# Layer-1 attention blocks: sigmoid and residual work of one block moved into the edge loop of the next, on ScalarE and VectorE

A Trainium2 kernel in raw Bass, reviewed for correctness before it was run.

## The reference

~~~python
import numpy as np
import jax
import jax.numpy as jnp
def _softmax(x, axis=-1):
    return jax.nn.softmax(x, axis=axis)
def _gelu(x):
    return jax.nn.gelu(x, approximate=True)
def _silu(x):
    return jax.nn.silu(x)
def _sigmoid(x):
    return jax.nn.sigmoid(x)
def _layernorm(x, axis=-1, eps=1e-05):
    m = jnp.mean(x, axis=axis, keepdims=True)
    v = jnp.var(x, axis=axis, keepdims=True)
    return (x - m) / jnp.sqrt(v + eps)
def _scatter_add(tgt, idx, src, axis=0):
    return tgt.at[idx].add(src)
def _segment_sum(src, seg, n):
    return jax.ops.segment_sum(src, seg, n)
kernel_name = 'mk_adj_resnorm_d4_adj_r2_275dcd'
def setup_inputs(seed: int=0):
    np.random.seed(seed)
    _w = jnp.asarray
    def _rec_inputs():
        import jax
        import jax.numpy as jnp
        _gk = jax.random.key(seed)
        x = -0.0002928 + 1 * jax.random.normal(jax.random.fold_in(_gk, 1), (2048, 256), jnp.float32)
        _w = (1.0 + jnp.arange(2048, dtype=jnp.float32)) ** (-0.5)
        _w = _w / _w.mean()
        _pij = jnp.clip(0.00195312 * _w[:, None] * _w[None, :], 0.0, 1.0)
        _a = jax.random.uniform(jax.random.fold_in(_gk, 2), (2048, 2048)) < _pij
        _af = _a.astype(jnp.float32)
        adj = _af
        return (x, adj)
    x, adj = _rec_inputs()
    def _L0_gnn_setup():
        import jax, jax.numpy as jnp
        import numpy as np
        N = 4096
        D_IN = 256
        D_OUT = 256
        NEG_BIG = -9000000000000000.0
        key = jax.random.key(seed)
        kx, ka, kw, kb, kn, ke = jax.random.split(key, 6)
        x = jax.random.normal(kx, (N, D_IN), dtype=jnp.float32)
        adj = (jax.random.uniform(ka, (N, N)) > 0.9).astype(jnp.float32)
        stdv = 1.0 / np.sqrt(D_OUT)
        weight = jax.random.uniform(kw, (D_IN, D_OUT), minval=-stdv, maxval=stdv, dtype=jnp.float32)
        bias = jax.random.uniform(kb, (D_OUT,), minval=-stdv, maxval=stdv, dtype=jnp.float32)
        node_w = jax.random.uniform(kn, (D_IN, 1), minval=-1.0, maxval=1.0, dtype=jnp.float32)
        stdv_e = 1.0 / np.sqrt(D_IN)
        edge_w = jax.random.uniform(ke, (D_IN, D_IN), minval=-stdv_e, maxval=stdv_e, dtype=jnp.float32)
        return {'x': x, 'adj': adj, 'weight': weight, 'bias': bias, 'node_w': node_w, 'edge_w': edge_w}
    _L0_gnn_all = _L0_gnn_setup()
    _L0_gnn_in = {k: v for k, v in _L0_gnn_all.items() if k in ('weight', 'bias', 'node_w', 'edge_w')}
    del _L0_gnn_all
    def _L1_gnn_setup():
        import jax, jax.numpy as jnp
        import numpy as np
        N = 3072
        D_IN = 256
        D_OUT = 256
        DENSITY = 0.005
        key = jax.random.key(seed)
        ks = jax.random.split(key, 12)
        x = jax.random.normal(ks[0], (N, D_IN), dtype=jnp.float32)
        adj_a = (jax.random.uniform(ks[1], (N, N)) < DENSITY).astype(jnp.float32)
        adj_b = (jax.random.uniform(ks[2], (N, N)) < DENSITY).astype(jnp.float32)
        W_sa = jax.random.normal(ks[3], (D_IN, D_OUT), dtype=jnp.float32) * (1.414 / np.sqrt(D_IN + D_OUT))
        a_sa = jax.random.normal(ks[4], (1, 2 * D_OUT), dtype=jnp.float32) * (1.414 / np.sqrt(1 + 2 * D_OUT))
        stdv = 1.0 / np.sqrt(D_OUT)
        W_gcnb = jax.random.uniform(ks[5], (D_IN, D_OUT), minval=-stdv, maxval=stdv, dtype=jnp.float32)
        b_gcnb = jax.random.uniform(ks[6], (D_OUT,), minval=-stdv, maxval=stdv, dtype=jnp.float32)
        s = 1.0 / np.sqrt(2 * D_IN)
        Wa = jax.random.uniform(ks[7], (1, 2 * D_IN), minval=-s, maxval=s, dtype=jnp.float32)
        ba = jax.random.uniform(ks[8], (1,), minval=-s, maxval=s, dtype=jnp.float32)
        Wb = jax.random.uniform(ks[9], (1, 2 * D_IN), minval=-s, maxval=s, dtype=jnp.float32)
        bb = jax.random.uniform(ks[10], (1,), minval=-s, maxval=s, dtype=jnp.float32)
        return {'x': x, 'adj_a': adj_a, 'adj_b': adj_b, 'W_sa': W_sa, 'a_sa': a_sa, 'W_gcnb': W_gcnb, 'b_gcnb': b_gcnb, 'Wa': Wa, 'ba': ba, 'Wb': Wb, 'bb': bb}
    _L1_gnn_all = _L1_gnn_setup()
    _L1_gnn_in = {k: v for k, v in _L1_gnn_all.items() if k in ('W_sa', 'a_sa', 'W_gcnb', 'b_gcnb', 'Wa', 'ba', 'Wb', 'bb')}
    del _L1_gnn_all
    def _L2_gnn_setup():
        import jax, jax.numpy as jnp
        import numpy as np
        N = 4096
        IN_F = 256
        OUT_F = 256
        key = jax.random.key(seed)
        k_x, k_adj, k_w = jax.random.split(key, 3)
        x = jax.random.normal(k_x, (N, IN_F), dtype=jnp.float32)
        adj = jax.random.uniform(k_adj, (N, N), dtype=jnp.float32)
        stdv = 1.0 / np.sqrt(OUT_F)
        weight = jax.random.uniform(k_w, (IN_F, OUT_F), dtype=jnp.float32, minval=-stdv, maxval=stdv)
        return {'x': x, 'adj': adj, 'weight': weight}
    _L2_gnn_all = _L2_gnn_setup()
    _L2_gnn_in = {k: v for k, v in _L2_gnn_all.items() if k in ('weight',)}
    del _L2_gnn_all
    def _L3_gnn_setup():
        import jax, jax.numpy as jnp
        import numpy as np
        N, NFEAT, NHID = (4096, 256, 512)
        def _gc(x, adj, W, b):
            return adj @ (x @ W) + b
        key = jax.random.key(seed)
        ks = jax.random.split(key, 8)
        def glorot(k, shape):
            bound = 1.0 / np.sqrt(shape[0])
            return jax.random.uniform(k, shape, jnp.float32, -bound, bound)
        return {'x': jax.random.normal(ks[0], (N, NFEAT), jnp.float32), 'adj': jax.random.uniform(ks[1], (N, N), jnp.float32), 'W1': glorot(ks[2], (NFEAT, NHID)), 'b1': glorot(ks[3], (NHID,)), 'W2': glorot(ks[4], (NHID, NHID)), 'b2': glorot(ks[5], (NHID,)), 'W3': glorot(ks[6], (NHID, NFEAT)), 'b3': glorot(ks[7], (NFEAT,))}
    _L3_gnn_all = _L3_gnn_setup()
    _L3_gnn_in = {k: v for k, v in _L3_gnn_all.items() if k in ('W1', 'b1', 'W2', 'b2', 'W3', 'b3')}
    del _L3_gnn_all
    return {'x': x, 'adj': adj, 'L0_gnn_weight': _L0_gnn_in['weight'], 'L0_gnn_bias': _L0_gnn_in['bias'], 'L0_gnn_node_w': _L0_gnn_in['node_w'], 'L0_gnn_edge_w': _L0_gnn_in['edge_w'], 'L1_gnn_W_sa': _L1_gnn_in['W_sa'], 'L1_gnn_a_sa': _L1_gnn_in['a_sa'], 'L1_gnn_W_gcnb': _L1_gnn_in['W_gcnb'], 'L1_gnn_b_gcnb': _L1_gnn_in['b_gcnb'], 'L1_gnn_Wa': _L1_gnn_in['Wa'], 'L1_gnn_ba': _L1_gnn_in['ba'], 'L1_gnn_Wb': _L1_gnn_in['Wb'], 'L1_gnn_bb': _L1_gnn_in['bb'], 'L2_gnn_weight': _L2_gnn_in['weight'], 'L3_gnn_W1': _L3_gnn_in['W1'], 'L3_gnn_b1': _L3_gnn_in['b1'], 'L3_gnn_W2': _L3_gnn_in['W2'], 'L3_gnn_b2': _L3_gnn_in['b2'], 'L3_gnn_W3': _L3_gnn_in['W3'], 'L3_gnn_b3': _L3_gnn_in['b3']}
def reference(x, adj, L0_gnn_weight, L0_gnn_bias, L0_gnn_node_w, L0_gnn_edge_w, L1_gnn_W_sa, L1_gnn_a_sa, L1_gnn_W_gcnb, L1_gnn_b_gcnb, L1_gnn_Wa, L1_gnn_ba, L1_gnn_Wb, L1_gnn_bb, L2_gnn_weight, L3_gnn_W1, L3_gnn_b1, L3_gnn_W2, L3_gnn_b2, L3_gnn_W3, L3_gnn_b3):
    import jax
    import jax.numpy as jnp
    def _L0_gnn_ref(x, adj, weight, bias, node_w, edge_w):
        import jax, jax.numpy as jnp
        import numpy as np
        N = 4096
        D_IN = 256
        D_OUT = 256
        NEG_BIG = -9000000000000000.0
        node_att = jax.nn.softmax(x @ node_w, axis=0)
        h = x @ edge_w
        e = h @ h.T
        e = jnp.where(adj > 0, e, NEG_BIG)
        edge_att = jax.nn.softmax(e, axis=1)
        combined_att = node_att * edge_att
        support = x @ weight
        output = adj * combined_att @ support
        return output + bias
    def _L1_gnn_ref(x, adj_a, adj_b, W_sa, a_sa, W_gcnb, b_gcnb, Wa, ba, Wb, bb):
        import jax, jax.numpy as jnp
        import numpy as np
        N = 3072
        D_IN = 256
        D_OUT = 256
        DENSITY = 0.005
        type_sum_a = adj_a @ x
        type_sum_b = adj_b @ x
        attn_a = jax.nn.sigmoid(jnp.concatenate([type_sum_a, x], axis=1) @ Wa.T + ba)
        attn_b = jax.nn.sigmoid(jnp.concatenate([type_sum_b, x], axis=1) @ Wb.T + bb)
        h = x @ W_sa
        Hd = h.shape[1]
        s_left = h @ a_sa[0, :Hd]
        s_right = h @ a_sa[0, Hd:]
        scores = s_left[:, None] + s_right[None, :]
        e = jnp.where(adj_a != 0, jnp.exp(-jax.nn.leaky_relu(scores, 0.01)), 0.0)
        attn = e / (jnp.sum(e, axis=1, keepdims=True) + 1e-05)
        x_a = attn @ h
        x_b = adj_b @ (x @ W_gcnb) + b_gcnb
        return jax.nn.sigmoid(attn_a * x_a + attn_b * x_b)
    def _L2_gnn_ref(x, adj, weight):
        import jax, jax.numpy as jnp
        import numpy as np
        N = 4096
        IN_F = 256
        OUT_F = 256
        n = adj.shape[0]
        adj_hat = adj + jnp.eye(n, dtype=adj.dtype)
        rowsum = adj_hat.sum(axis=1)
        d_inv_sqrt = jnp.power(rowsum, -0.5)
        d_inv_sqrt = jnp.where(jnp.isinf(d_inv_sqrt), 0.0, d_inv_sqrt)
        adj_norm = adj_hat * d_inv_sqrt[:, None] * d_inv_sqrt[None, :]
        support = x @ weight
        out = adj_norm @ support
        return jax.nn.relu(out)
    def _L3_gnn_ref(x, adj, W1, b1, W2, b2, W3, b3):
        import jax, jax.numpy as jnp
        import numpy as np
        N, NFEAT, NHID = (4096, 256, 512)
        def _gc(x, adj, W, b):
            return adj @ (x @ W) + b
        h = jax.nn.relu(_gc(x, adj, W1, b1))
        h = jax.nn.relu(_gc(h, adj, W2, b2))
        return _gc(h, adj, W3, b3)
    x = _layernorm(x + _L0_gnn_ref(x, adj, L0_gnn_weight, L0_gnn_bias, L0_gnn_node_w, L0_gnn_edge_w), axis=-1)
    x = _layernorm(x + _L1_gnn_ref(x, adj, adj, L1_gnn_W_sa, L1_gnn_a_sa, L1_gnn_W_gcnb, L1_gnn_b_gcnb, L1_gnn_Wa, L1_gnn_ba, L1_gnn_Wb, L1_gnn_bb), axis=-1)
    x = _layernorm(x + _L2_gnn_ref(x, adj, L2_gnn_weight), axis=-1)
    x = _layernorm(x + _L3_gnn_ref(x, adj, L3_gnn_W1, L3_gnn_b1, L3_gnn_W2, L3_gnn_b2, L3_gnn_W3, L3_gnn_b3), axis=-1)
    return x
_drawn_inputs = setup_inputs
def setup_inputs(seed=0):
    import zlib
    import numpy as np
    out = dict(_drawn_inputs(seed))
    spreads = {}
    factors = {'L0_gnn_weight': 64.0,
     'L0_gnn_node_w': 53.394,
     'L0_gnn_edge_w': 64.0,
     'L1_gnn_a_sa': 4.119,
     'L1_gnn_b_gcnb': 4.44,
     'L1_gnn_Wa': 3.806,
     'L3_gnn_b1': 3.803,
     'L3_gnn_b2': 5.655,
     'L3_gnn_b3': 3.177}
    for name, (base, spread) in spreads.items():
        noise = np.random.default_rng([zlib.crc32(name.encode()), seed]).standard_normal(out[name].shape)
        drawn = base * np.exp(spread * noise) if base else spread * noise
        out[name] = jnp.asarray(drawn.astype(out[name].dtype))
    for name, factor in factors.items():
        out[name] = (out[name] * factor).astype(out[name].dtype)
    return out
~~~

## The kernel before

This version passed the check below.

Parts that the change does not touch are left out, as marked.

~~~python
from contextlib import ExitStack
import numpy as np
import concourse.bass as bass
from concourse import mybir
F32 = mybir.dt.float32
F32R = mybir.dt.float32r
BF16 = mybir.dt.bfloat16
F16 = mybir.dt.float16
ALU = mybir.AluOpType
ACT = mybir.ActivationFunctionType
AX_X = mybir.AxisListType.X
RMAX = bass.bass_isa.ReduceOp.max
RADD = bass.bass_isa.ReduceOp.add
HI, LO = 0, 1
class Chain:
    def __init__(self, eng, sem):
        self.eng, self.sem, self.base, self.n = eng, sem, 0, 0
    def link(self, ins):
        ins.then_inc(self.sem, 1)
        self.n += 1
        self.eng.wait_ge(self.sem, self.base + self.n)
    def enter(self, i, per_round):
# ... lines 23 to 30 left out
def pause(eng, turns):
    eng.sem_inc(turns, 1)
def tile(tensor, t):
    return tensor[:, bass.ds(t, 1), :].rearrange("p a d -> p (a d)")
def build(nc, x_in, adj_in, w0_in, b0_in, node_in, edge_in, wsa_in, asa_in, wg_in, bg_in,
          wa_in, ba_in, wb_in, bb_in, wl2_in, W1_in, b1_in, W2_in, b2_in, W3_in, b3_in, out):
    N, D = x_in.shape
    HID = W1_in.shape[1]
    P = 128
    T = N // P
    KD = D // P
    KH = HID // P
    CB = 512
    B = N // CB
    TB = CB // P
    HALF = N // 2
    BIG = 9.0e15
    FAR = 1.0e38
    EPS = 1e-5
    SLOPE = 0.01
    XS = 2048.0
    TOP = 16384.0
    RE = 4
    PAIRS = T // 2
    G_BANK = (6, 7, 4, 5)
    AHEAD = 3
# ... lines 57 to 65 left out
    with ctx:
        def sb(stack, name, shape, dt=F32):
            return stack.enter_context(nc.sbuf_tensor(name, shape, dt))
        def pair(stack, name, shape, dt=F32R):
            return [sb(stack, name + n, shape, dt) for n in ("_hi", "_lo")]
        def sem(name):
            return ctx.enter_context(nc.semaphore(name))
# ... lines 73 to 105 left out
        PT = pair(main0, "PT", [P, T, P])
# ... lines 107 to 111 left out
        Z = sb(main0, "Z", [P, 2])
# ... lines 113 to 119 left out
        H = pair(lay1, "H", [P, T, D + 2])
# ... lines 121 to 160 left out
        F = sb(w3, "F", [P, T, D])
# ... lines 162 to 169 left out
        G = sb(lay23, "G", [P, T + AHEAD, HID])
        lay23.close()
        lay123.close()
        ps = ctx.enter_context(nc.psum_tensor("ps", [P, 8, CB], F32))
# ... lines 174 to 214 left out
        CREDITS = {"act": ((h_f, 2), (r_copied, 2), (relu_ready, TB)), "dve": ((h_lo, 2), (y2_ready, 2))}
# ... lines 216 to 218 left out
        def _(sp):
# ... lines 220 to 255 left out
            with sp.Fori(0, T // 2) as i:
                for u in range(2):
                    sp.wait_ge(y_normed, 3 * T + 2 * i + u + 1)
                    sp.dma_start(out[bass.ds((2 * i + u) * P, P), :], ob[:, u, :]).then_inc(o_stored[u], 16)
            for u in range(2):
                sp.wait_ge(o_stored[u], 16 * (T // 2))
        @block.gpsimd
        def _(pool):
# ... lines 264 to 282 left out
            def bias_x(t, u, before=0):
                wait_from(pool, xb_used, before + t)
                nc.gpsimd.tensor_tensor(xb[:, u, :], tile(x, t), brow[:, :], ALU.add).then_inc(xb_ready, 1)
            pool.wait_ge(w0_landed, 64)
            for c in range(B):
# ... lines 288 to 308 left out
            own.link(nc.gpsimd.tensor_tensor(dinv[:, :], deg[:, :, 0], deg[:, :, 1], ALU.add))
            own.link(nc.gpsimd.tensor_tensor(dinv[:, :], dinv[:, :], ones[:, :], ALU.add))
            nc.gpsimd.tensor_tensor(dinv[:, :], dinv[:, :], mhalf[:, :], ALU.pow).then_inc(dinv_ready, 1)
            for t in range(T):
# ... lines 313 to 359 left out
        def _(pe):
            mm = nc.tensor.matmul
            def project(to, s, cols, w, width, tiles=None):
                tiles = tiles or range(KD)
                for k in tiles:
                    for a, b in ((HI, HI), (HI, LO), (LO, HI)):
                        ins = mm(to, s[a][:, k, cols], w[b][:, k, 0:width],
                                 start=(k == 0 and (a, b) == (HI, HI)),
                                 stop=(k == tiles[-1] and a == LO))
                return ins
            pe.wait_ge(const_ready, 3)
            for n in range(P0_GROUPS):
# ... lines 372 to 380 left out
                elif n < 4 * B:
# ... lines 382 to 385 left out
                    for k in range(KD):
                        for p, q in ((HI, HI), (HI, LO), (LO, HI)):
                            ins = mm(bank(to), wes[p][:, k, o * P:(o + 1) * P], xT0[q][:, k, b * CB:(b + 1) * CB],
                                     start=(k == 0 and (p, q) == (HI, HI)), stop=(k == KD - 1 and p == LO))
                else:
                    t = n - 4 * B
                    ins = project(bank(to, D + 2), xT0, slice(t * P, (t + 1) * P), w0s, D + 2)
                ins.then_inc(p0_mm, 1)
            def scores(t, u, banks):
                pe.wait_ge(h_staged, 2 * (t + 1))
                for c in banks:
                    if c % 2 == 0:
                        wait_from(pe, e_read, 2 * (t - 1) + c // 2 + 1)
                    for k in range(KD):
                        for p, q in ((HI, HI), (HI, LO), (LO, HI)):
                            ins = mm(bank(c), hst[p][:, u, k, :], hT[q][:, k, c * CB:(c + 1) * CB],
                                     start=(k == 0 and (p, q) == (HI, HI)), stop=(k == KD - 1 and p == LO))
                    if c % 2:
                        ins.then_inc(e_mm, 1)
# ... lines 405 to 412 left out
            def weighted(t, u, between=lambda: None, after=lambda: None):
# ... lines 414 to 423 left out
                def times(g):
# ... lines 425 to 427 left out
                    for j in range(4):
                        jt = 4 * g + j
                        for part in ((HI, LO) if jt == 0 else (LO, HI)):
# ... lines 431 to 433 left out
                            else:
                                ins = mm(bank(7, D), PT[LO][:, jt, :], sup[:, jt, 0:D], start=False, stop=False,
                                         skip_group_check=True)
                    return ins
                turn(0)
                turn(1)
# ... lines 440 to 447 left out
            def round0(t, u):
                if isinstance(t, int) and t == 0:
                    scores(t, u, range(B))
                    adj_transpose(t, 0)
                    adj_transpose(t, 1)
                    return
                scores(t, u, range(B - 1))
                def between():
# ... lines 456 to 466 left out
            for n in range(P1_GROUPS):
# ... lines 468 to 482 left out
                else:
# ... lines 484 to 486 left out
                    for k in range(KD):
                        for p, q in ((HI, HI), (HI, LO), (LO, HI)):
                            ins = mm(bank(to), wlb[p][:, k, :], xT1[q][:, k, b * CB:(b + 1) * CB],
                                     start=(k == 0 and (p, q) == (HI, HI)), stop=(k == KD - 1 and p == LO))
                ins.then_inc(p1_mm, 1)
            def aggregate_tiles(layer, b, f, jts, diag=False):
                for jt in jts:
                    if jt == 0:
                        wait_from(pe, agg_lo, (layer * B + b) * KD + f - 1)
                    if f == 0 and isinstance(b, int) and b == 0:
                        pe.wait_ge(conv_lo, layer * T + jt + 1)
                    for part in (HI, LO):
                        ins = mm(bank(4 + f), x16[:, part, jt, f * P:(f + 1) * P],
                                 adjT[:, jt, bass.ds(b * CB, CB)], start=(jt == 0 and part == HI),
                                 stop=(jt == T - 1 and part == LO))
                    if diag and jt == 0:
                        if isinstance(b, int) and b == 0:
                            pe.wait_ge(conv_lo, layer * T + TB)
                        for k in range(TB):
                            for part in (HI, LO):
                                mm(ps[:, 4 + f, k * P:(k + 1) * P],
                                   tile(x16[:, part, :, f * P:(f + 1) * P], b * TB + k),
                                   identb[:, :], start=False, stop=False, skip_group_check=True)
                    if jt == T - 1:
# ... lines 511 to 513 left out
            def attend(b, pair):
                pe.wait_ge(es_lo, b * PAIRS + pair + 1)
                if pair == 0:
                    wait_from(pe, z_ready, b * TB)
                for jt in (2 * pair, 2 * pair + 1):
                    for k in range(TB):
                        for p, q in ((HI, HI), (HI, LO), (LO, HI)):
                            ins = mm(bank(k, D + 2), es[p][:, jt % RE, k * P:(k + 1) * P], H[q][:, jt, :],
                                     start=(jt == 0 and (p, q) == (HI, HI)), stop=(jt == T - 1 and p == LO))
                ins.then_inc(e_used, 1)
            def neighbours(b):
                pe.wait_ge(agg_lo, (b + 1) * KD)
                wait_from(pe, g_ev, b * TB)
                for k in range(TB):
                    project(bank(G_BANK[k], D + 2), agg, slice(k * P, (k + 1) * P), wgs, D + 2).then_inc(g_mm, 1)
            def block1(b):
                for pair in range(PAIRS):
                    jts = (2 * pair, 2 * pair + 1)
                    if pair == 0:
# ... lines 533 to 542 left out
            neighbours(0)
            block1(0)
            with pe.Fori(1, B - 1) as b:
                block1(b)
            for pair in range(PAIRS):
                attend(B - 1, pair)
            pe.drain().then_inc(l1_done, 1)
# ... lines 550 to 565 left out
            def hidden1(b):
                pe.wait_ge(agg_lo, (2 * B + b + 1) * KD)
                for o in range(KH):
                    pe.wait_ge(h_f, 2 + b * KH + o - 1)
                    for k in range(KD):
                        for p, q in ((HI, HI), (HI, LO), (LO, HI)):
                            ins = mm(bank(o % 2), W1s[p][:, k, o * P:(o + 1) * P], agg[q][:, k, :],
                                     start=(k == 0 and (p, q) == (HI, HI)), stop=(k == KD - 1 and p == LO))
                    ins.then_inc(h_mm, 1)
            def rows(b, ws, width):
                for k in range(TB):
                    n = b * TB + k
                    pe.wait_ge(r_copied, 2 + n - 1)
                    for o in range(KH):
                        if k == 0:
                            pe.wait_ge(h_lo, 2 + b * KH + o + 1)
                        for p, q in ((HI, HI), (HI, LO), (LO, HI)):
                            ins = mm(bank(2 + k % 2, width), hh[p][:, o, k * P:(k + 1) * P], ws[q][:, o, :],
                                     start=(o == 0 and (p, q) == (HI, HI)), stop=(o == KH - 1 and p == LO))
                    ins.then_inc(r_mm, 1)
            pe.wait_ge(l2_done, 4)
# ... lines 587 to 597 left out
            def hidden2(b, o):
                pe.wait_ge(h_f, 2 + (B + b - 1) * KH + o + 1)
                for jt in range(T):
                    for part in (HI, LO):
                        ins = mm(bank(4 + o), g16(jt, part, o * P, P), adjT[:, jt, bass.ds(b * CB, CB)],
                                 start=(jt == 0 and part == HI), stop=(jt == T - 1 and part == LO))
                ins.then_inc(h_mm, 1)
            for jt in range(T):
                pe.wait_ge(c3_lo, jt + 1)
                for o in range(KH):
                    for part in (HI, LO):
                        ins = mm(bank(4 + o), g16(jt, part, o * P, P), adjT[:, jt, 0:CB],
                                 start=(jt == 0 and part == HI), stop=(jt == T - 1 and part == LO))
                    if jt == T - 1:
                        ins.then_inc(h_mm, 1)
# ... lines 613 to 620 left out
            def out3(t, u):
                wait_from(pe, o3_read, t - 1)
                for jt in range(T):
                    if isinstance(t, int) and t == 0:
                        pe.wait_ge(c3_lo, T + jt + 1)
                    ins = mm(bank(u), adjT[:, jt, bass.ds(t * P, P)], f16[:, jt, :], start=(jt == 0),
# ... lines 627 to 634 left out
        def _(act):
            own = Chain(act, act_own)
            for s, n in CREDITS["act"]:
                act.sem_inc(s, n)
            run = nc.scalar.activation
            for n in range(P0_GROUPS):
                act.wait_ge(p0_mm, n + 1)
                b, f, t = n // KD % B, n % KD, n - 4 * B
                to = (xT0[HI][:, f, b * CB:(b + 1) * CB] if n < 2 * B else
                      hT[HI][:, f, b * CB:(b + 1) * CB] if n < 4 * B else sup[:, t, 0:D])
                run(to, bank(4 + n % 4, CB if n < 4 * B else D), ACT.Copy).then_inc(p0_hi, 1)
            def cast(t):
                for k in range(2):
                    act.wait_ge(adj_landed[k], 16 * (t + 1))
                    wait_from(act, adj_tr, 2 * (t - 1) + k + 1)
                    wait_from(act, fill_ready, t)
                    run(adjb[:, k * HALF:(k + 1) * HALF], adjf[:, k, :], ACT.Copy,
                        accum_out=tile(deg, t)[:, k:k + 1]).then_inc(adj_cast, 1)
            def pt_high(t, g):
                act.wait_ge(pt_tr, t * TB + g + 1)
                run(PT[HI][:, 4 * g:4 * g + 4, :], bank(4 + g % 2).rearrange("p (a b) -> p a b", b=P), ACT.Copy) \
                    .then_inc(pt_hi, 1)
            def round0(t, u, more=True):
                if not (isinstance(t, int) and t == 0):
                    for g in range(4):
                        pt_high(t - 1, g)
                act.wait_ge(e_maxed, t + 1)
                wait_from(act, pv_read, t - 1)
                run(em[:, u, :], em[:, u, :], ACT.Exp, bias=negm[:, u:u + 1], accum_out=Z[:, u:u + 1]) \
                    .then_inc(exp_done, 1)
                act.wait_ge(adj_tr, 2 * t + 2)
                run(adjT[:, T // 2:T, bass.ds(t * P, P)],
                    ps[:, 6, :].bitcast(BF16).rearrange("p (a b) -> p a b", b=P), ACT.Copy).then_inc(adj_ev[1], 1)
                if more:
                    cast(t + 1)
            cast(0)
            act.wait_ge(node_neg, 1)
            run(nl[:, :], nl[:, :], ACT.Exp, bias=nst[:, 2:3], accum_out=nst[:, 3:4]).then_inc(node_exp, 1)
            round0(0, 0)
            round0(1, 1)
            with act.Fori(1, T // 2 - 1) as i:
                for u in range(2):
                    round0(2 * i + u, u)
            round0(T - 2, 0)
            round0(T - 1, 1, more=False)
            for g in range(4):
                pt_high(T - 1, g)
            act.drain().then_inc(l0_done, 1)
            act.wait_ge(l0_done, 4)
            for n in range(P1_GROUPS):
                act.wait_ge(p1_mm, n + 1)
                b, f, t = n // KD, n % KD, n - 2 * B
                if n < 2 * B:
                    run(xT1[HI][:, f, b * CB:(b + 1) * CB], bank(n % 4), ACT.Copy).then_inc(p1_hi, 1)
                elif n < P1_SPLITS:
                    own.link(run(vj[:, t, :], ps[:, n % 4, D:D + 1], ACT.Exp, scale=-SLOPE))
                    run(H[HI][:, t, 0:D], bank(n % 4, D), ACT.Copy, scale=vj[:, t, :]).then_inc(p1_hi, 1)
                else:
                    b = n - P1_SPLITS
                    run(slrow[:, b * CB:(b + 1) * CB], bank(n % 4), ACT.Copy).then_inc(p1_hi, 1)
            run(H[HI][:, :, D:D + 1], vj[:, :, :], ACT.Copy).then_inc(H_ready, 1)
            act.wait_ge(ex_ready, 1)
            run(wi[:, :], ex[:, :, 1], ACT.Exp, scale=SLOPE).then_inc(w_exp, 1)
            def agg_high(layer, b, f):
                act.wait_ge(agg_mm, (layer * B + b) * KD + f + 1)
                run(agg[HI][:, f, :], bank(4 + f), ACT.Copy, scale=1.0 / XS).then_inc(agg_hi, 1)
            def edge_exp(b, pair):
                n, s = b * PAIRS + pair, slice(2 * pair % RE, 2 * pair % RE + 2)
                act.wait_ge(tm_ready, 2 * (n + 1))
                wait_from(act, e_used, n + 1 - RE // 2)
                run(es[HI][:, s, :], tm[:, s, :], ACT.Exp, scale=SLOPE - 1.0)
                wait_from(act, es_lo, n + 1 - RE // 2)
                run(ef[:, s, :], tm[:, s, :], ACT.Exp, scale=SLOPE - 1.0).then_inc(ef_ready, 1)
            def gates(b):
                act.wait_ge(g_ev, (b + 1) * TB)
                run(gate[:, :, :], gate[:, :, :], ACT.Tanh, scale=0.5).then_inc(gate_tanh, 1)
            def gated(b):
                act.wait_ge(gate_ready, b + 1)
                for k in range(TB):
                    run(g4[:, k, :], g4[:, k, :], ACT.Copy, scale=gate[:, k, 1:2]).then_inc(gated_ready, 1)
            def sigmoids(b):
                for k in range(TB):
                    m = b * TB + k
                    act.wait_ge(z_ready, m + 1)
                    own.link(run(z[:, k, :], z[:, k, :], ACT.Tanh, scale=0.5))
                    act.wait_ge(y_normed, T + m - 1)
                    run(y[:, k % 2, :], z[:, k, :], ACT.Copy, scale=0.5, bias=0.5).then_inc(sig_ready, 1)
            def block1(b):
                for pair in range(PAIRS):
                    if pair > 0:
                        edge_exp(b, pair)
                    if pair == 0:
                        gates(b)
                    if pair == 1:
                        gated(b)
                for f in range(KD):
                    agg_high(0, b + 1, f)
                edge_exp(b + 1, 0)
                sigmoids(b)
            act.wait_ge(p1_lo, P1_SPLITS)
            edge_exp(0, 0)
            for f in range(KD):
                agg_high(0, 0, f)
            block1(0)
            with act.Fori(1, B - 1) as b:
                own.enter(b - 1, TB)
                block1(b)
            own.leave(B - 2)
            gates(B - 1)
            edge_exp(B - 1, 1)
            gated(B - 1)
            for pair in range(2, PAIRS):
                edge_exp(B - 1, pair)
            sigmoids(B - 1)
            act.drain().then_inc(l1_done, 1)
            act.wait_ge(l1_done, 4)
            act.wait_ge(dsc_ready, 1)
            for t in range(T):
                run(x16[:, HI, t, :], x[:, t, :], ACT.Copy, scale=dsc[:, t:t + 1]).then_inc(conv_hi, 1)
            def relu2(b):
                for k in range(TB):
                    n = b * TB + k
                    act.wait_ge(o2_mm, n + 1)
                    act.wait_ge(y2_ready, 2 + n - 1)
                    run(xb[:, k % 2, :], bank(k, D), ACT.Relu, scale=dinv[:, bass.ds(n, 1)]).then_inc(relu_ready, 1)
            agg_high(1, 0, 0)
            with act.Fori(1, B) as b:
                agg_high(1, b - 1, 1)
                relu2(b - 1)
                agg_high(1, b, 0)
            agg_high(1, B - 1, 1)
            relu2(B - 1)
            act.drain().then_inc(l2_done, 1)
            act.wait_ge(l2_done, 4)
            for t in range(T):
                run(x16[:, HI, t, :], x[:, t, :], ACT.Copy, scale=XS).then_inc(conv_hi, 1)
            act.wait_ge(wh_landed, 80)
            def hidden(b, o, frm, bias, scale):
                n = b * KH + o
                act.wait_ge(h_mm, n + 1)
                run(hh[HI][:, o, :], bank(frm), ACT.Relu, bias=bias[:, o:o + 1], scale=scale)
                act.wait_ge(h_lo, 2 + n - 1)
                run(hf[:, o % 2, :], bank(frm), ACT.Relu, bias=bias[:, o:o + 1], scale=scale).then_inc(h_f, 1)
            def rows(b, to, first, width):
                for k in range(TB):
                    act.wait_ge(r_mm, b * TB + k + 1)
                    run(tile(to, b * TB + k + first), bank(2 + k % 2, width), ACT.Copy).then_inc(r_copied, 1)
            def mid(b):
                for o in range(KH):
                    hidden(b, o, o % 2, b1c, 1.0)
                rows(b, G, AHEAD, HID)
            agg_high(2, 0, 0)
            with act.Fori(1, B) as b:
                agg_high(2, b - 1, 1)
                mid(b - 1)
                agg_high(2, b, 0)
            agg_high(2, B - 1, 1)
            mid(B - 1)
            act.drain().then_inc(h1_done, 1)
            act.wait_ge(scale_ready, 1)
            for t in range(T):
                wait_from(act, c3_lo, t - AHEAD + 1)
                run(g16(t, HI), G[:, t + AHEAD, :], ACT.Copy, scale=g1[:, 2:3]).then_inc(c3_hi, 1)
            act.wait_ge(h1_done, 4)
            for o in range(KH):
# ... lines 800 to 807 left out
            for t in range(T):
                run(f16[:, t, 0:D], F[:, t, :], ACT.Copy, scale=g1[:, 2:3]).then_inc(c3_hi, 1)
        @block.vector
        def _(dve):
            own = Chain(dve, dve_own)
            for s, n in CREDITS["dve"]:
                dve.sem_inc(s, n)
            tt, stt, ts = nc.vector.tensor_tensor, nc.vector.scalar_tensor_tensor, nc.vector.tensor_scalar
            def split(full, parts):
                own.link(nc.vector.tensor_copy(parts[HI][:, :, :], full))
                own.link(tt(parts[LO][:, :, :], full, parts[HI][:, :, :].bitcast(F32), ALU.subtract))
            def low(to, frm, high):
                return tt(to, frm, high.bitcast(F32), ALU.subtract)
            def normed(m, u, to):
                dve.wait_ge(rstd_ready, m + 1)
                ts(to, y[:, u, :], mv[:, u, 0:1], rstd[:, u, 1:2], ALU.subtract, ALU.mult).then_inc(y_normed, 1)
            def y_free(m):
                dve.wait_ge(y_normed, m - 1)
            def moments(u):
                own.link(nc.vector.bn_stats(stats[:, u, :], y[:, u, :]))
                pause(dve, turns)
# ... lines 829 to 847 left out
            def masked_max(t, u, h):
# ... lines 849 to 852 left out
                cols = slice(h * HALF, (h + 1) * HALF)
                nc.vector.tensor_tensor_reduce(out=em[:, u, cols], in0=banks, in1=fill[:, cols], scale=1.0,
                                               scalar=-3.0e38, op0=ALU.add, op1=ALU.max,
                                               accum_out=mx[:, u, h:h + 1]).then_inc(e_read, 1)
            def pt_low(t, g):
# ... lines 858 to 861 left out
            def final0(t, u):
                dve.wait_ge(exp_done, t + 1)
                own.link(ts(rowf[:, u, 0:1], negm[:, u:u + 1], BIG / 2, nl[:, bass.ds(t, 1)], ALU.is_lt, ALU.mult))
                own.link(nc.vector.reciprocal(rowf[:, u, 1:2], Z[:, u:u + 1]))
                own.link(tt(rowf[:, u, 2:3], rowf[:, u, 0:1], rowf[:, u, 1:2], ALU.mult))
                dve.wait_ge(pv_mm, t + 1)
                dve.wait_ge(xb_ready, t + 1)
                stt(y[:, u, :], bank(7, D), rowf[:, u, 2:3], xb[:, u, :], ALU.mult, ALU.add).then_inc(xb_used, 1)
                dve.wait_ge(xb_used, t + 1)
                stt(y[:, u, :], ps[:, 7, D:2 * D], rowf[:, u, 2:3], y[:, u, :], ALU.mult, ALU.add) \
                    .then_inc(pv_read, 1)
                dve.wait_ge(pv_read, t + 1)
                moments(u)
            def round0(t, u):
                first = isinstance(t, int) and t == 0
                if not (isinstance(t, int) and t < 2):
                    normed(t - 2, u, tile(x, t - 2))
                dve.wait_ge(adj_cast, 2 * t + 2)
                ts(fill[:, :], adjb[:, :], -1.0, BIG, ALU.add, ALU.mult).then_inc(fill_ready, 1)
                dve.wait_ge(fill_ready, t + 1)
                masked_max(t, u, 0)
                if not first:
                    pt_low(t - 1, 0)
                    pt_low(t - 1, 1)
                masked_max(t, u, 1)
                dve.wait_ge(e_read, 2 * t + 2)
                ts(negm[:, u:u + 1], mx[:, u, 0:1], mx[:, u, 1:2], -1.0, ALU.max, ALU.mult).then_inc(e_maxed, 1)
                if not first:
                    pt_low(t - 1, 2)
                dve.wait_ge(adj_tr, 2 * t + 1)
                nc.vector.tensor_copy(adjT[:, 0:T // 2, bass.ds(t * P, P)],
                                      ps[:, 6, :].bitcast(BF16).rearrange("p (a b) -> p a b", b=P)) \
                    .then_inc(adj_ev[0], 1)
                if not first:
                    pt_low(t - 1, 3)
                    final0(t - 1, 1 - u)
# ... lines 898 to 907 left out
            own.leave(T // 2 - 1)
            normed(T - 2, 0, x[:, T - 2, :])
            for g in range(4):
                pt_low(T - 1, g)
            final0(T - 1, 1)
            normed(T - 1, 1, x[:, T - 1, :])
            dve.drain().then_inc(l0_done, 1)
            dve.wait_ge(l0_done, 4)
# ... lines 916 to 921 left out
            for k in range(KD):
                for g, c in ((0, D), (1, 0)):
                    own.link(nc.vector.tensor_tensor_reduce(
                        out=scr[:, :], in0=wsx[:, k, 0:D], in1=arow[:, c:c + D], scale=1.0, scalar=0.0,
                        op0=ALU.mult, op1=ALU.add, accum_out=wsx[:, k, D + g:D + g + 1]))
            split(wgx[:, :, :], wgs)
            own.link(nc.vector.tensor_copy(wss[HI][:, :, :], wsx[:, :, :]))
            low(wss[LO][:, :, :], wsx[:, :, :], wss[HI][:, :, :]).then_inc(w_ready, 1)
            for n in range(2 * B, P1_SPLITS):
# ... lines 931 to 936 left out
                stt(x16[:, LO, t, :], x[:, t, :], XS, x16[:, HI, t, :], ALU.mult, ALU.subtract) \
                    .then_inc(conv_lo, 1)
            own.link(tt(ex[:, :, 2:4], ex[:, :, 2:4], bab[:, :, :].to_broadcast([P, T, 2]), ALU.add))
            dve.sem_inc(ex_ready, 1)
            for part in (HI, LO):
# ... lines 942 to 945 left out
            ts(dsc[:, :], dinv[:, :], XS, None, ALU.mult).then_inc(dsc_ready, 1)
            dve.wait_ge(w_exp, 1)
            own.link(ts(wi[:, :], wi[:, :], EPS, None, ALU.mult))
            dve.wait_ge(p1_mm, P1_GROUPS)
            dve.wait_ge(p1_hi, P1_GROUPS)
            def agg_low(layer, b, f):
                dve.wait_ge(agg_hi, (layer * B + b) * KD + f + 1)
                stt(agg[LO][:, f, :], bank(4 + f), 1.0 / XS, agg[HI][:, f, :].bitcast(F32),
                    ALU.mult, ALU.subtract).then_inc(agg_lo, 1)
            def edge_scores(b, pair):
                j0 = 2 * pair
                own.link(ts(nb[:, :, :], adjT[:, j0:j0 + 2, bass.ds(b * CB, CB)], -1.0, -FAR, ALU.add, ALU.mult))
                wait_from(dve, ef_ready, b * PAIRS + pair + 1 - RE // 2)
                for jt in (j0, j0 + 1):
                    stt(tm[:, jt % RE, :], slrow[:, bass.ds(b * CB, CB)], ex[:, jt, 0:1], nb[:, jt % 2, :],
                        ALU.add, ALU.max).then_inc(tm_ready, 1)
                dve.wait_ge(tm_ready, 2 * (b * PAIRS + pair + 1))
            def edge_low(b, pair):
                n, s = b * PAIRS + pair, slice(2 * pair % RE, 2 * pair % RE + 2)
                dve.wait_ge(ef_ready, n + 1)
                wait_from(dve, e_used, n + 1 - RE // 2)
                low(es[LO][:, s, :], ef[:, s, :], es[HI][:, s, :]).then_inc(es_lo, 1)
            def neighbours(b):
                for k in range(TB):
                    n = b * TB + k
                    dve.wait_ge(g_mm, n + 1)
                    own.link(tt(g4[:, k, :], bank(G_BANK[k], D), brow[:, :], ALU.add))
                    tt(gate[:, k, :], ps[:, G_BANK[k], D:D + 2], tile(ex, n)[:, 2:4], ALU.add).then_inc(g_ev, 1)
            def make_gates(b):
                dve.wait_ge(gate_tanh, b + 1)
                ts(gate[:, :, :], gate[:, :, :], 0.5, 0.5, ALU.mult, ALU.add).then_inc(gate_ready, 1)
            def joined(b):
                dve.wait_ge(e_used, (b + 1) * PAIRS)
                own.link(tt(rz[:, :], ps[:, 0:TB, D:D + 1].rearrange("p a b -> p (a b)"),
                            wi[:, bass.ds(b * TB, TB)], ALU.add))
                own.link(nc.vector.reciprocal(rz[:, :], rz[:, :]))
                dve.wait_ge(gate_ready, b + 1)
                own.link(tt(rz[:, :], rz[:, :], gate[:, :, 0], ALU.mult))
                for k in range(TB):
                    n = b * TB + k
                    dve.wait_ge(gated_ready, n + 1)
                    wait_from(dve, sig_ready, n + 1 - TB)
                    stt(z[:, k, :], bank(k, D), rz[:, k:k + 1], g4[:, k, :], ALU.mult, ALU.add) \
                        .then_inc(z_ready, 1)
                dve.wait_ge(z_ready, (b + 1) * TB)
            def residuals(b):
                for k in range(TB):
                    n = b * TB + k
                    dve.wait_ge(sig_ready, n + 1)
                    own.link(tt(y[:, k % 2, :], y[:, k % 2, :], tile(x, n), ALU.add))
                    moments(k % 2)
                    if k:
                        normed(T + n - 1, (k - 1) % 2, tile(x, n - 1))
                normed(T + b * TB + TB - 1, (TB - 1) % 2, tile(x, b * TB + TB - 1))
            LINKS1 = PAIRS + TB + 3 + 2 * TB
            def block1(b):
                make_gates(b)
                for pair in range(1, PAIRS):
                    edge_scores(b, pair)
                    edge_low(b, pair - 1)
                for f in range(KD):
                    agg_low(0, b + 1, f)
                edge_scores(b + 1, 0)
                edge_low(b, PAIRS - 1)
                joined(b)
                neighbours(b + 1)
                residuals(b)
            edge_scores(0, 0)
            for f in range(KD):
                agg_low(0, 0, f)
            neighbours(0)
            block1(0)
            with dve.Fori(1, B - 1) as b:
                own.enter(b - 1, LINKS1)
                block1(b)
            own.leave(B - 2)
            make_gates(B - 1)
            for pair in range(1, PAIRS):
                edge_scores(B - 1, pair)
                edge_low(B - 1, pair - 1)
            edge_low(B - 1, PAIRS - 1)
            joined(B - 1)
            residuals(B - 1)
            dve.drain().then_inc(l1_done, 1)
            dve.wait_ge(l1_done, 4)
            for t in range(T):
                dve.wait_ge(conv_hi, T + t + 1)
                stt(x16[:, LO, t, :], x[:, t, :], dsc[:, t:t + 1], x16[:, HI, t, :], ALU.mult, ALU.subtract) \
                    .then_inc(conv_lo, 1)
            dve.wait_ge(wt2_landed, 16)
            own.link(nc.vector.tensor_copy(wls[HI][:, :, :], wlf[:, :, :]))
            low(wls[LO][:, :, :], wlf[:, :, :], wls[HI][:, :, :]).then_inc(w_ready, 1)
            def block2(b):
                for k in range(TB):
                    n = b * TB + k
                    dve.wait_ge(relu_ready, TB + n + 1)
                    if k >= 2:
                        normed(2 * T + n - 2, k % 2, tile(x, n - 2))
                    y_free(2 * T + n)
                    tt(y[:, k % 2, :], xb[:, k % 2, :], tile(x, n), ALU.add).then_inc(y2_ready, 1)
                    dve.wait_ge(y2_ready, 2 + n + 1)
                    moments(k % 2)
                for k in (TB - 2, TB - 1):
                    normed(2 * T + b * TB + k, k % 2, tile(x, b * TB + k))
            agg_low(1, 0, 0)
            with dve.Fori(1, B) as b:
                own.enter(b - 1, TB)
                agg_low(1, b - 1, 1)
                block2(b - 1)
                agg_low(1, b, 0)
            own.leave(B - 1)
            agg_low(1, B - 1, 1)
            block2(B - 1)
            dve.drain().then_inc(l2_done, 1)
            dve.wait_ge(l2_done, 4)
            for t in range(T):
                dve.wait_ge(conv_hi, 2 * T + t + 1)
                stt(x16[:, LO, t, :], x[:, t, :], XS, x16[:, HI, t, :], ALU.mult, ALU.subtract) \
                    .then_inc(conv_lo, 1)
            def hidden_low(b):
                for o in range(KH):
                    dve.wait_ge(h_f, 2 + b * KH + o + 1)
                    low(hh[LO][:, o, :], hf[:, o % 2, :], hh[HI][:, o, :]).then_inc(h_lo, 1)
            def rows_max(b, of, ahead, first=0):
                for k in range(TB):
                    n = b * TB + k
                    dve.wait_ge(r_copied, 2 + n + 1)
                    nc.vector.tensor_reduce(gm[:, bass.ds(n - first, 1)], tile(of, n - first + ahead), AX_X,
                                            ALU.max, apply_absolute_value=True).then_inc(r_maxed, 1)
            def scales(n):
# ... lines 1076 to 1107 left out
            def final3(t, u):
                y_free(3 * T + t)
                dve.wait_ge(o3_mm, t + 1)
                dve.wait_ge(xb_ready, T + t + 1)
                stt(y[:, u, :], bank(u, D), g1[:, 3:4], xb[:, u, :], ALU.mult, ALU.add).then_inc(xb_used, 1)
                dve.wait_ge(xb_used, T + t + 1)
                stt(y[:, u, :], ps[:, u, D:2 * D], g1[:, 3:4], y[:, u, :], ALU.mult, ALU.add).then_inc(o3_read, 1)
                dve.wait_ge(o3_read, t + 1)
                moments(u)
            def store3(t, u, stored):
                wait_from(dve, o_stored[u], 16 * stored)
                normed(3 * T + t, u, ob[:, u, :])
            final3(0, 0)
            final3(1, 1)
# ... lines 1122 to 1132 left out
            store3(T - 1, 1, T // 2 - 1)
    return nc
_INS = ['x', 'adj', 'L0_gnn_weight', 'L0_gnn_bias', 'L0_gnn_node_w', 'L0_gnn_edge_w', 'L1_gnn_W_sa', 'L1_gnn_a_sa',
        'L1_gnn_W_gcnb', 'L1_gnn_b_gcnb', 'L1_gnn_Wa', 'L1_gnn_ba', 'L1_gnn_Wb', 'L1_gnn_bb', 'L2_gnn_weight',
        'L3_gnn_W1', 'L3_gnn_b1', 'L3_gnn_W2', 'L3_gnn_b2', 'L3_gnn_W3', 'L3_gnn_b3']
def kernel(**inputs):
# ... lines 1139 to 1142 left out
    for name in _INS:
        a = np.ascontiguousarray(inputs[name])
        arrays[f"in_{name}"] = a
        args.append(nc.dram_tensor(f"in_{name}", a.shape, mybir.dt.from_np(a.dtype), kind="ExternalInput").ap())
    out = nc.dram_tensor("out", inputs["x"].shape, F32, kind="ExternalOutput").ap()
    build(nc, *args, out)
    return run_bass_kernel_spmd(nc, [arrays], core_ids=[0]).results[0]["out"]
~~~

## The change

The change software-pipelines the layer-1 blocks. The sigmoid, residual add and layernorm of block b-1 are split into one step per row tile and spread over edge pairs 2 to 5 of block b. Edge pairs 0 and 1 of the next block are computed at the end of the current one, so that TensorE always has exponentials ready and does not wait out the epilogue. The last block now goes through the same `block1`, followed by its own four sigmoid and residual steps.

~~~diff
--- before.py
+++ after.py
@@ -711,42 +711,41 @@
             def gated(b):
                 act.wait_ge(gate_ready, b + 1)
                 for k in range(TB):
                     run(g4[:, k, :], g4[:, k, :], ACT.Copy, scale=gate[:, k, 1:2]).then_inc(gated_ready, 1)
-            def sigmoids(b):
-                for k in range(TB):
-                    m = b * TB + k
-                    act.wait_ge(z_ready, m + 1)
-                    own.link(run(z[:, k, :], z[:, k, :], ACT.Tanh, scale=0.5))
-                    act.wait_ge(y_normed, T + m - 1)
-                    run(y[:, k % 2, :], z[:, k, :], ACT.Copy, scale=0.5, bias=0.5).then_inc(sig_ready, 1)
+            def sigmoid(b, k):
+                m = b * TB + k
+                act.wait_ge(z_ready, m + 1)
+                own.link(run(z[:, k, :], z[:, k, :], ACT.Tanh, scale=0.5))
+                act.wait_ge(y_normed, T + m - 1)
+                run(y[:, k % 2, :], z[:, k, :], ACT.Copy, scale=0.5, bias=0.5).then_inc(sig_ready, 1)
             def block1(b):
-                for pair in range(PAIRS):
-                    if pair > 0:
-                        edge_exp(b, pair)
-                    if pair == 0:
+                for pair in range(2, PAIRS):
+                    edge_exp(b, pair)
+                    if pair == 2:
                         gates(b)
-                    if pair == 1:
+                    if pair == 3:
                         gated(b)
-                for f in range(KD):
-                    agg_high(0, b + 1, f)
-                edge_exp(b + 1, 0)
-                sigmoids(b)
+                    if not (isinstance(b, int) and b == 0) and pair - 2 < TB:
+                        sigmoid(b - 1, pair - 2)
+                if not (isinstance(b, int) and b == B - 1):
+                    for f in range(KD):
+                        agg_high(0, b + 1, f)
+                    edge_exp(b + 1, 0)
+                    edge_exp(b + 1, 1)
             act.wait_ge(p1_lo, P1_SPLITS)
             edge_exp(0, 0)
+            edge_exp(0, 1)
             for f in range(KD):
                 agg_high(0, 0, f)
             block1(0)
             with act.Fori(1, B - 1) as b:
                 own.enter(b - 1, TB)
                 block1(b)
             own.leave(B - 2)
-            gates(B - 1)
-            edge_exp(B - 1, 1)
-            gated(B - 1)
-            for pair in range(2, PAIRS):
-                edge_exp(B - 1, pair)
-            sigmoids(B - 1)
+            block1(B - 1)
+            for k in range(TB):
+                sigmoid(B - 1, k)
             act.drain().then_inc(l1_done, 1)
             act.wait_ge(l1_done, 4)
             act.wait_ge(dsc_ready, 1)
             for t in range(T):
@@ -987,46 +986,54 @@
                     wait_from(dve, sig_ready, n + 1 - TB)
                     stt(z[:, k, :], bank(k, D), rz[:, k:k + 1], g4[:, k, :], ALU.mult, ALU.add) \
                         .then_inc(z_ready, 1)
                 dve.wait_ge(z_ready, (b + 1) * TB)
-            def residuals(b):
-                for k in range(TB):
-                    n = b * TB + k
-                    dve.wait_ge(sig_ready, n + 1)
-                    own.link(tt(y[:, k % 2, :], y[:, k % 2, :], tile(x, n), ALU.add))
-                    moments(k % 2)
-                    if k:
-                        normed(T + n - 1, (k - 1) % 2, tile(x, n - 1))
-                normed(T + b * TB + TB - 1, (TB - 1) % 2, tile(x, b * TB + TB - 1))
+            def residual(b, k):
+                n = b * TB + k
+                dve.wait_ge(sig_ready, n + 1)
+                own.link(tt(y[:, k % 2, :], y[:, k % 2, :], tile(x, n), ALU.add))
+                moments(k % 2)
+                if k:
+                    normed(T + n - 1, (k - 1) % 2, tile(x, n - 1))
+                if k == TB - 1:
+                    normed(T + n, k % 2, tile(x, n))
             LINKS1 = PAIRS + TB + 3 + 2 * TB
             def block1(b):
-                make_gates(b)
-                for pair in range(1, PAIRS):
+                for pair in range(2, PAIRS):
                     edge_scores(b, pair)
-                    edge_low(b, pair - 1)
+                    if pair > 2:
+                        edge_low(b, pair - 1)
+                    if pair == 4:
+                        make_gates(b)
+                    if not (isinstance(b, int) and b == 0) and pair - 2 < TB:
+                        residual(b - 1, pair - 2)
+                edge_low(b, PAIRS - 1)
+                if isinstance(b, int) and b == B - 1:
+                    joined(b)
+                    return
                 for f in range(KD):
                     agg_low(0, b + 1, f)
                 edge_scores(b + 1, 0)
-                edge_low(b, PAIRS - 1)
+                edge_low(b + 1, 0)
                 joined(b)
+                edge_scores(b + 1, 1)
                 neighbours(b + 1)
-                residuals(b)
+                edge_low(b + 1, 1)
             edge_scores(0, 0)
+            edge_scores(0, 1)
+            edge_low(0, 0)
+            edge_low(0, 1)
             for f in range(KD):
                 agg_low(0, 0, f)
             neighbours(0)
             block1(0)
             with dve.Fori(1, B - 1) as b:
                 own.enter(b - 1, LINKS1)
                 block1(b)
             own.leave(B - 2)
-            make_gates(B - 1)
-            for pair in range(1, PAIRS):
-                edge_scores(B - 1, pair)
-                edge_low(B - 1, pair - 1)
-            edge_low(B - 1, PAIRS - 1)
-            joined(B - 1)
-            residuals(B - 1)
+            block1(B - 1)
+            for k in range(TB):
+                residual(B - 1, k)
             dve.drain().then_inc(l1_done, 1)
             dve.wait_ge(l1_done, 4)
             for t in range(T):
                 dve.wait_ge(conv_hi, T + t + 1)
~~~

## The check

The check is the build for the chip, then a run in the instruction-level simulator with its race detector on. The run must end, and the outputs must be finite and agree with the reference within bounds. The ways it can end:

A. it passes
B. a data race: two accesses to the same memory (SBUF, PSUM or DRAM) that nothing orders, a PSUM bank conflict among them
C. a semaphore race: a wait that different increments can meet, or an increment or clear that is not ordered with a wait and can change what the wait sees
D. deadlock or hang: instructions wait on each other for ever, whether the build finds the cycle, the simulator stops, or the run times out
E. NaN or inf turns up in an output or on the way
F. wrong values: finite, but they differ from the reference by more than the check allows
G. a read of memory that was never written or still holds another tile's data, or an access out of bounds
H. the build refuses the kernel: no space, an operand or instruction that the hardware rules do not allow, or a check of the builder such as low-precision accumulation
I. the chip stops the program with an error

## The review, before the run

Sizes: T=16, B=4, TB=4, PAIRS=8, RE=4. TensorE and GpSimd code is unchanged, so the risk lies in the new program order on ScalarE and VectorE.

**Chain counts: safe.** VectorE links per loop trip are 8 edge_scores (pairs 2–7, then 0 and 1 of b+1), 3 in `joined`, 4 in `neighbours` and 8 in the residuals. That is 23, equal to `LINKS1`. ScalarE has 4 per trip, as `own.enter(b - 1, TB)` says.

**tm, ef, es rings: safe.** Each ring holds two pairs.
- The order of n = 8b+pair stays monotone on both engines.
- `edge_scores` waits for ef_ready ≥ n-1. `edge_exp` waits for e_used and es_lo ≥ n-1. `edge_low` waits for ef_ready ≥ n+1 and e_used ≥ n-1.
- At the block seam, `edge_low(b + 1, 0)` needs attend(b,6), whose es_lo was posted earlier. `edge_low(b, PAIRS - 1)` now precedes `agg_low`, and it needs only attend(b,5).

**z, g4, gate: safe as buffers.**
- `joined(b)` rewrites z[k] only after `wait_from(dve, sig_ready, n + 1 - TB)`, which is sigmoid(b-1,k).
- `neighbours(b+1)` follows `joined(b)`, which has waited for gated_ready and z_ready.

**y slots: safe.** Sigmoid m waits for y_normed ≥ T+m-1. `normed(T+m-2)` comes from residual m-1, or from the previous block's tail.

**Banks: safe.** Banks 0–3 are still guarded by z_ready before attend(b,0). Banks 4–7 keep the agg_lo and g_ev waits.

**Order of the gate handshake against the sigmoid handshake: not safe.** Two handshakes between ScalarE and VectorE now interleave.

ScalarE, block b ≥ 1:
- pair 2: edge_exp(b,2), gates(b), sigmoid(b-1,0)
- pair 3: edge_exp(b,3), gated(b), sigmoid(b-1,1)

VectorE, block b ≥ 1:
- pair 2: edge_scores(b,2), residual(b-1,0)
- pair 3: edge_scores(b,3), edge_low(b,2), residual(b-1,1)
- pair 4: edge_scores(b,4), edge_low(b,3), make_gates(b), residual(b-1,2)

Block 0 has no sigmoid or residual steps. VectorE therefore reaches make_gates(0), gate_ready becomes 1, and gated(0) proceeds.

In the first loop trip, b=1:
1. sigmoid(0,0) posts sig_ready = 1 and residual(0,0) runs.
2. ScalarE finishes edge_exp(1,3) and enters gated(1), at `act.wait_ge(gate_ready, b + 1)`, which needs 2. The count is 1.
3. The second increment comes from `make_gates(1)`, which VectorE issues only at `if pair == 4`.
4. VectorE is in pair 3. It has done edge_low(1,2) and waits in residual(0,1) at `dve.wait_ge(sig_ready, n + 1)` with n=1, so it needs 2. The count is 1.
5. The second sig_ready comes from sigmoid(0,1), which stands behind gated(1) in ScalarE's pair 3.

Each engine waits for an increment that lies behind the other's wait. Engine streams run in program order, so neither can pass. `CREDITS` holds no entry for sig_ready or gate_ready, and no other increment of either appears in the shown code. The `isinstance(b, int) and b == 0` test does not exempt the loop trips, so the residual is emitted there. TensorE then starves in attend(1,3) on es_lo ≥ 12, with 11 posted.

The old order had no such cycle: `make_gates(b)` opened VectorE's block, and all sigmoids came after all gating. Issuing make_gates before the pair-3 residual would break the cycle, since gates(b) already ran in ScalarE's pair 2.

**Could something fail earlier?** The prologue and block 0 use the same guards as before, with pair 1 moved ahead of the first aggregation. The SBUF overlay is not shown, so es[LO] being written earlier carries a small race risk. Numerics and shapes are unchanged.

Least trusted place: gated(b) at pair 3 against make_gates(b) at pair 4, with sigmoid and residual step 1 between them.

A 3%, B 2%, C 1%, D 92%, E 0.5%, F 0.5%, G 0.5%, H 0.5%, I 0%.

Forecast: D.

## The result

The version deadlocked.

~~~text
DeadlockException: Deadlock detected!
simulate(): machine quiescent with 45 timeline(s) still parked — deadlock:
  core 0 I-104: parked on SemWait { wait: SyncWait { sync_type: semaphore, id: 147, ant_name: Some("l1_done"), wait_mode: sem_ge_imm, wait_value: Some(4), wait_reg: None }, receive_overhead_ns: 0 }
  core 0 I-1924: parked on DeviceAcquire { device: Engine { engine: PE, component: WAIT_STAGE }, role: OTHER, parts: DeviceParts { mask: 65535, mode: 0 } }
  core 0 I-1924: parked on SemWait { wait: SyncWait { sync_type: semaphore, id: 165, ant_name: Some("es_lo"), wait_mode: sem_ge_reg, wait_value: None, wait_reg: Some("PE_tmp_1921") }, receive_overhead_ns: 29 }
  core 0 I-1925: parked on DeviceAcquire { device: Engine { engine: PE, component: WAIT_STAGE }, role: OTHER, parts: DeviceParts { mask: 65535, mode: 0 } }
  core 0 I-1926: parked on DeviceAcquire { device: Engine { engine: PE, component: WAIT_STAGE }, role: OTHER, parts: DeviceParts { mask: 65535, mode: 0 } }
  core 0 I-1927: parked on DeviceAcquire { device: Engine { engine: PE, component: WAIT_STAGE }, role: OTHER, parts: DeviceParts { mask: 65535, mode: 0 } }
  core 0 I-1928: parked on DeviceAcquire { device: Engine { engine: PE, component: WAIT_STAGE }, role: OTHER, parts: DeviceParts { mask: 65535, mode: 0 } }
  core 0 I-1929: parked on DeviceAcquire { device: Engine { engine: PE, component: WAIT_STAGE }, role: OTHER, parts: DeviceParts { mask: 65535, mode: 0 } }
  core 0 I-1930: parked on DeviceAcquire { device: Engine { engine: PE, component: WAIT_STAGE }, role: OTHER, parts: DeviceParts { mask: 65535, mode: 0 } }
  core 0 I-1931: parked on DeviceAcquire { device: Engine { engine: PE, component: WAIT_STAGE }, role: OTHER, parts: DeviceParts { mask: 65535, mode: 0 } }
  core 0 I-1939: parked on DeviceAcquire { device: Engine { engine: PE, component: WAIT_STAGE }, role: OTHER, parts: DeviceParts { mask: 65
~~~

## The repair

A later version passed the same check. Against the failing version:

~~~diff
--- before.py
+++ after.py
@@ -717,19 +717,19 @@
                 act.wait_ge(z_ready, m + 1)
                 own.link(run(z[:, k, :], z[:, k, :], ACT.Tanh, scale=0.5))
                 act.wait_ge(y_normed, T + m - 1)
                 run(y[:, k % 2, :], z[:, k, :], ACT.Copy, scale=0.5, bias=0.5).then_inc(sig_ready, 1)
             def block1(b):
                 for pair in range(2, PAIRS):
                     edge_exp(b, pair)
                     if pair == 2:
                         gates(b)
-                    if pair == 3:
+                    if pair == 6:
                         gated(b)
                     if not (isinstance(b, int) and b == 0) and pair - 2 < TB:
                         sigmoid(b - 1, pair - 2)
                 if not (isinstance(b, int) and b == B - 1):
                     for f in range(KD):
                         agg_high(0, b + 1, f)
                     edge_exp(b + 1, 0)
                     edge_exp(b + 1, 1)
             act.wait_ge(p1_lo, P1_SPLITS)
~~~

## Why

**The fault.** Two handshakes between ScalarE and VectorE run in opposite order in the new `block1`. They are `gate_ready` (VectorE to ScalarE) and `sig_ready` (ScalarE to VectorE).

For a block b ≥ 1, ScalarE's program order around the cycle is:
- pair 2: `edge_exp(b, 2)`, `gates(b)`, `sigmoid(b - 1, 0)`
- pair 3: `edge_exp(b, 3)`, then `gated(b)` under `if pair == 3:`, then `sigmoid(b - 1, 1)`

VectorE's program order is:
- pair 2: `edge_scores(b, 2)`, `residual(b - 1, 0)`
- pair 3: `edge_scores(b, 3)`, `edge_low(b, 2)`, `residual(b - 1, 1)`
- pair 4: `edge_scores(b, 4)`, `edge_low(b, 3)`, then `make_gates(b)` under `if pair == 4:`

On ScalarE the waiter is `gated(b)`, and the holder `sigmoid(b - 1, 1)` stands behind it. On VectorE the waiter is `residual(b - 1, 1)`, and the holder `make_gates(b)` stands behind it. Each engine waits for what the other posts only after its own wait.

**The numbers for b=1, the first loop trip.** Block 0 passes because the `isinstance(b, int) and b == 0` test leaves out its sigmoids and residuals. VectorE reaches `make_gates(0)` unhindered and `gate_ready` becomes 1.

In trip b=1, `sigmoid(0, 0)` raises `sig_ready` to 1 and `residual(0, 0)` passes. `gated(1)` then stops at `act.wait_ge(gate_ready, b + 1)`, needing 2 with the count at 1. `residual(0, 1)` stops at `dve.wait_ge(sig_ready, n + 1)` with n=1, also needing 2 with the count at 1.

**The tool's message.** VectorE never reaches `edge_low(1, 3)`. `es_lo` has then received 8 increments from block 0 and 3 from pairs 0, 1 and 2 of block 1, which makes 11. TensorE's `attend(1, 3)` needs 12 at `pe.wait_ge(es_lo, b * PAIRS + pair + 1)`. The tool shows a PE wait on `es_lo` in mode `sem_ge_reg`, which fits a target computed from a loop variable. The PE `WAIT_STAGE` entries are consistent with instructions queued behind it. The `l1_done` wait for 4 is downstream, since TensorE, ScalarE and VectorE each post an increment of it at the end of the layer, which none of the three can reach.

**The repair.** One line changes: `if pair == 3:` becomes `if pair == 6:` for `gated(b)`. All four sigmoids of the previous block, at pairs 2 to 5, now stand before the `gate_ready` wait. VectorE can pass `residual(b - 1, 0)` and `residual(b - 1, 1)`, reach `make_gates(b)` at pair 4, and raise `gate_ready` before ScalarE asks for it.

The rest of the order also closes. `edge_exp(b, 6)` needs `edge_scores(b, 6)`, which follows `residual(b - 1, 3)`, and the `sig_ready` count which that step needs from ScalarE is posted by the sigmoid at pair 5.

This is a cure. No wait or count was removed, and `joined(b)` still waits for `gated_ready` before `neighbours(b + 1)` rewrites `g4` and `gate`. No other line of the repair differs.

By the same counting, pair 4 would do for `gated(b)`, and so would `make_gates(b)` before VectorE's pair-3 residual. Both are not run.

**What is not settled.** The printed output breaks off before any entry that names `gate_ready` or `sig_ready`. The value held in `PE_tmp_1921` is not shown, so trip b=1 comes from the code. The one-line repair that passes is the strongest support for this cycle.

## On a chip

The fault would hang a chip too. The Trainium skill's architecture page says that the engines have their own instruction streams and synchronise only through semaphores, and "Debugging Trainium Hangs" lists an unsatisfiable set of semaphore waits as a cause of hangs. No run on a chip is shown.

## The review in hindsight

The review was right in both letter and cause. The deciding step was to write the two program orders side by side, pair by pair, for a block with b ≥ 1, instead of checking each semaphore by itself. Taken alone, `sig_ready` and `gate_ready` each have a producer and enough increments in total; only the interleaving shows that each producer sits behind the other wait.

It also saw why block 0 hides the fault: the test on b leaves out the sigmoids and residuals there. It carried the numbers through to TensorE's starvation on `es_lo` at 12 with 11 posted, and the tool does show PE parked on `es_lo`.

The remedy it named, `make_gates` ahead of the pair-3 residual, differs from the repair that was run, which moved `gated(b)` to pair 6. Both break the same cycle by counting, but only the latter has a run behind it. The review shows no real flaw.

## What to carry to other kernels

When work from one block is moved into the loop of the next, list each engine's new program order next to the other's and check every pair of handshakes that run in opposite directions. Matching totals of increments and waits are not enough: a producer that stands behind a wait in its own stream can close a cycle. Trace the first trip in which the moved work is really emitted, since a first block that skips it can pass and hide the fault. A wait that the tool shows on a third engine may only be the consequence.
